# Graph neighbour aggregation, layer normalisation and a gated mixture-of-experts feed-forward

A Trainium2 kernel in raw Bass, and a series of changes to it. Each change is traced through the code, then its result is given.

The kernel aggregates edge-weighted neighbour rows for 3125 nodes, applies a linear layer with residual and normalisation, then a feed-forward network with shared and gated expert parts. The vector engine first prepares statistics, edge positions and window starts, and reduces a set of fault measures to `flag`, which selects a general loop or a fast path. On the fast path the tensor, scalar and vector engines follow lists built by `schedule()`, with some nodes summed from gathered rows and others from loaded edge records. The sync, scalar and GPSIMD queues move data, and matmul results pass through PSUM. The engines are ordered by explicit semaphores, and so are dependent instructions of the vector engine itself.

## The inputs

The reference program's inputs, by name, type and shape:

~~~text
x: float32 [3125, 256]
src: int32 [50000]
dst: int32 [50000]
edge_weight: float32 [50000]
L0_gnn_W: float32 [256, 256]
L0_gnn_b: float32 [256]
L0_ffn_sW1: float32 [256, 256]
L0_ffn_sb1: float32 [256]
L0_ffn_sW2: float32 [256, 128]
L0_ffn_sb2: float32 [128]
L0_ffn_sW3: float32 [128, 256]
L0_ffn_sb3: float32 [256]
L0_ffn_eW1: float32 [4, 256, 128]
L0_ffn_eb1: float32 [4, 128]
L0_ffn_eW2: float32 [4, 128, 64]
L0_ffn_eb2: float32 [4, 64]
L0_ffn_eW3: float32 [4, 64, 256]
L0_ffn_eb3: float32 [4, 256]
L0_ffn_gW: float32 [256, 4]
L0_ffn_gb: float32 [4]
~~~

## The kernel

This version passes the check below. Parts that the changes do not touch are left out, as marked.

~~~python
from collections import namedtuple
from contextlib import ExitStack
import concourse.bass as bass
from concourse import mybir
P = 128
F32 = mybir.dt.float32
I32 = mybir.dt.int32
ALU = mybir.AluOpType
ACT = mybir.ActivationFunctionType
AX_X = mybir.AxisListType.X
LN_EPS = 1e-5
N_NODES, N_EDGES, D = 3125, 50000, 256
KD = D // P
N_TILES = -(-N_NODES // P)
TAIL = N_NODES - (N_TILES - 1) * P
PAIR = 2 * P
N_CHUNKS = -(-N_EDGES // P)
TAIL_EDGES = N_EDGES - (N_CHUNKS - 1) * P
STEP = 8
COLS = 392
E = 4
H1 = 6
GEN = 4
MARGIN = 28
G_TILES = 18
G_NODES = G_TILES * P
G_CHUNKS = -(-(G_NODES + MARGIN) // STEP)
SLOT = 32
TRIPLE = 3
BATCH = 12
QUADS = 3
N_BATCHES = -(-G_CHUNKS // BATCH)
BASES = 4 * N_BATCHES
BELOW = MARGIN
REACH = STEP * (BATCH - 1) + 2 * MARGIN + STEP
RING = 3
KEEP = 6
ROW_SLOTS = RING * BATCH
WIN = 5
HI = N_TILES
GROUP = 4
BLOCK = 16
STEPS_A, STEPS_B, LOOK = 7, 8, 12
THRESH = STEPS_A * STEPS_B
PADDED = 408
FAR = 1.0e6
Unit = namedtuple("Unit", "kind i tile T tok")
GATHERED = [Unit("G", i, 2 * i, 2, PAIR) for i in range(8)]
GATHERED += [Unit("G", 8 + i, 16 + i, 1, P) for i in range(2)]
DENSE = [Unit("D", 0, 18, 2, PAIR), Unit("D", 1, 20, 2, PAIR), Unit("D", 2, 22, 1, P),
         Unit("D", 3, 23, 2, P + TAIL)]
WINDOWS = [-(-u.tok // WIN) for u in DENSE]
LOADED = [-(-n // GROUP) * GROUP for n in WINDOWS]
REC0 = [sum(LOADED[:v]) for v in range(len(DENSE))]
N_WINDOWS = sum(LOADED)
assert N_EDGES == N_NODES * P // STEP and max(WINDOWS) < THRESH
def chunk_at(b, pos):
    order = [TRIPLE * g + i for i in range(TRIPLE) for g in range(4)]
    order = [j for j in order if b * BATCH + j < G_CHUNKS]
    return order[pos]
def batch_size(b):
    return min(BATCH, G_CHUNKS - b * BATCH)
def quad(b, i):
    return [(pos, chunk_at(b, pos)) for pos in range(batch_size(b)) if chunk_at(b, pos) % TRIPLE == i]
def batches_of(u):
    lo, hi = u.tile * P, u.tile * P + u.tok
    step = STEP * BATCH
    return [b for b in range(N_BATCHES) if step * b - BELOW < hi and step * b - BELOW + REACH > lo]
def users_of(b):
    return [u for u in GATHERED if b in batches_of(u)]
GROUPS = [(v, g) for v in range(len(DENSE)) for g in range(-(-WINDOWS[v] // GROUP))]
BLOCKS = [(v, t0, min(BLOCK, LOADED[v] - t0)) for v in range(len(DENSE))
          for t0 in range(0, LOADED[v], BLOCK)]
def block_of(v, g):
    return [(w, t0 // BLOCK) for w, t0, _ in BLOCKS].index((v, g * GROUP // BLOCK))
def schedule():
    orders = {n: [] for n in ("pe", "act", "dve")}
    done, units = {}, []
    now, clock, gather = 33.0, 36.0, {}
    quads = [(b, i) for b in range(N_BATCHES) for i in range(QUADS)]
    for b, i in quads:
        clock += 1.25 * len(quad(b, i))
        gather[b, i] = clock + 3.0
    pieces = []
    for v in range(len(DENSE)):
        pieces += [("build", k) for k, (w, g) in enumerate(GROUPS) if w == v]
        pieces += [("mult", v, h) for h in range(HI)]
    names = ("lin", "turn", "l1a", "l1b", "l1c", "l2", "tgt", "spr", "l3")
    waiting = {"G": list(GATHERED), "D": list(DENSE)}
    open_units, merged = [], []
    def put(engine, at, *item):
        orders[engine].append((at, len(orders[engine]), item))
    def after(item, plus=0.0):
        return done[item] + plus if item in done else 1e9
    def quad_ready(b, i):
        t = gather[b, i]
        if i == 0 and b > 0:
            t = max(t, after(("quad", b - 1, QUADS - 1), 0.9))
        if i == 0 and b >= KEEP:
            t = max([t] + [after(("merge", u)) for u in users_of(b - KEEP)])
        return t
    def data_ready(u):
        if u.kind == "G":
            return after(("quad", batches_of(u)[-1], QUADS - 1), 0.9)
        return after(("mult", u.i, HI - 1), 0.9)
    def start_ready(u):
        t = data_ready(u)
        return max(t, after(("lin", units[-1]), 0.8)) if units else t
    def step_ready(name, u):
        q = units.index(u)
        before = units[q - 1] if q else None
        def free(step, plus):
            return after((step, before), plus) if before else 0.0
        return {"lin": lambda: max(after(("merge", u), 0.9) if u.kind == "G" else 0.0, free("lin", 0.8)),
                "turn": lambda: max(after(("lin", u), 3.6), free("tgt", 0.6)),
                "l1a": lambda: max(after(("turn", u), 0.8), free("l2", 1.3)),
                "l1b": lambda: 0.0,
                "l1c": lambda: after(("l1a", u), 1.0),
                "l2": lambda: after(("l1c", u), 1.0),
                "tgt": lambda: after(("l1a", u), 5.0),
                "spr": lambda: max(after(("tgt", u), 0.6), free("l3", 0.8)),
                "l3": lambda: max(after(("spr", u), 1.0), after(("l2", u), 1.9))}[name]()
    def piece_ready(item):
        if item[0] == "build":
            k = item[1]
            v, g = GROUPS[k]
            t = 16.0 + 0.65 * (REC0[v] + g // 4 * BLOCK + BLOCK)
            t = max(t, after(("build", k - 1), 1.6)) if k else t
            return max(t, after(("mult", v - 1, HI - 1))) if v and g == 0 else t
        _, v, h = item
        if h:
            return 0.0
        t = after(("build", max(k for k, (w, g) in enumerate(GROUPS) if w == v)), 1.0)
        return max(t, after(("lin", DENSE[v - 1]))) if v else t
    def cost(item):
        name = item[0]
        if name in ("quad", "build"):
            return 0.63 if name == "quad" else 1.13
        u = DENSE[item[1]] if name == "mult" else item[1]
        half = u.tok / PAIR
        return {"mult": 0.86 * half, "merge": 0.5 * len(batches_of(u)), "lin": 1.88 * half,
                "turn": 0.65 * half, "l1a": 2.75 * half, "l1b": 1.75 * half, "l1c": 1.75 * half,
                "l2": 1.95 * half, "tgt": 0.35, "spr": 1.15 * half, "l3": 4.5 * half}[name]
    while quads or pieces or open_units or waiting["G"] or waiting["D"]:
        ready = []
        if quads:
            ready.append((quad_ready(*quads[0]), 0, ("quad",) + quads[0]))
        for rank, (u, left) in enumerate(open_units):
            ready.append((step_ready(left[0], u), 2 + rank, (left[0], u)))
        if len(open_units) < 2:
            for u in [waiting[kind][0] for kind in "DG" if waiting[kind]]:
                ready.append((start_ready(u), 1, ("merge" if u.kind == "G" else "lin", u)))
        if pieces:
            ready.append((piece_ready(pieces[0]), 9, pieces[0]))
        now = max(now, min(r[0] for r in ready))
        _, _, item = min((r for r in ready if r[0] <= now), key=lambda r: (r[1], r[0]))
        name, of = item[0], item[1]
        if name == "quad":
            quads.pop(0)
        elif name in ("build", "mult"):
            pieces.pop(0)
        elif of not in units:
            units.append(of)
            waiting[of.kind].pop(0)
            open_units.append((of, list(names if name == "merge" else names[1:])))
        else:
            left = next(l for u, l in open_units if u == of)
            left.pop(0)
            open_units = [(u, l) for u, l in open_units if l]
        begin, now = now, now + cost(item)
        done[item] = now
        put("pe", begin, *item)
        if name == "quad":
            b, i = item[1:]
            if i == 0:
                put("dve", max(after(("quad", b - RING, QUADS - 1), 0.05) if b >= RING else 0.0,
                               begin - 6.0), "select", b)
                put("dve", max([begin - 5.0] + ([done[("merge", u)] + 0.05 for u in users_of(b - KEEP)]
                                                if b >= KEEP else [])), "place", b)
            if i == QUADS - 1:
                put("act", now + 0.1, "windows", b)
        elif name == "build":
            v, g = GROUPS[of]
            if g * GROUP % BLOCK == 0:
                put("dve", max(0.0, begin - 5.5), "records", block_of(v, g))
            put("dve", max(after(("build", of - RING), 0.05) if of >= RING else 0.0, begin - 4.0),
                "onehot", of)
            put("act", now + 0.1, "built", of)
        elif name == "mult":
            if item[2] == HI - 1:
                put("act", now + 0.1, "sums", DENSE[of])
        elif name == "merge":
            put("act", now + 0.1, "sums", of)
        elif name == "lin":
            put("dve", begin - 2.0, "bias", of)
            put("dve", now + 0.1, "residual", of)
            put("act", now + 1.7, "std", of)
            put("dve", now + 2.2, "norm", of)
        elif name == "turn":
            put("act", now + 0.1, "xt", of)
        elif name == "l1a":
            put("dve", begin + 0.5, "route", of)
            put("act", begin + 1.2, "ex", of)
            put("dve", begin + 2.6, "rank", of)
            put("act", now + 0.1, "h1a", of)
            put("act", max(now + 0.2, begin + 3.6), "gex", of)
            put("dve", max(now + 0.3, begin + 4.6), "mix", of)
        elif name == "l1b":
            put("act", max(now + 0.1, done[("l1a", of)] + 0.9), "h1b", of)
        elif name == "l1c":
            put("act", max(now + 0.1, done[("l1a", of)] + 1.5), "h1", of)
        elif name == "l2":
            put("act", now + 0.1, "h2", of)
        elif name == "tgt":
            put("dve", now + 0.1, "turned", of)
        elif name == "spr":
            put("dve", max(now + 0.1, done[("l2", of)] + 1.0), "weigh", of)
        elif name == "l3":
            put("dve", now + 0.1, "finish", of)
    return {e: [item for _, _, item in sorted(o, key=lambda r: r[:2])] for e, o in orders.items()}, units
ORDER, UNITS = schedule()
class WorkingSet:
    pass
def build(nc, x, src, src_tail, dst, dst_tail, nxt, nxt_tail, wgt, wgt_tail, rec, gnn_wt, gnn_b, sw1,
          ew1, b1, sw2, ew2, b2, sw3, ew3, b3, gate_w, gate_b, out, force_general=False):
    table = nc.dram_tensor("normalised_rows", [N_NODES, D], F32)
    assert UNITS[0].tok == PAIR and len(UNITS) == len(GATHERED) + len(DENSE)
    with ExitStack() as ctx:
        def sb(name, shape, dt=F32):
            return ctx.enter_context(nc.sbuf_tensor(name, shape, dt))
        def bank(name):
            return ctx.enter_context(nc.psum_tensor(name, [P, 512], F32))
        def sem(name):
            return ctx.enter_context(nc.semaphore(name))
# ... lines 235 to 337 left out
        agg_ps = ctx.enter_context(nc.psum_tensor("agg_ps", [P, KD, 512], F32))
# ... lines 339 to 342 left out
        def by_half(t):
            return t[:, :].rearrange("p (k n) -> p k n", k=2)
        LG = 0
        MT = P
# ... lines 347 to 413 left out
        N_LOADS = 13
        block = ctx.enter_context(nc.Block())
        def rows_of(unit):
            return [min(unit.tok - t * P, P) for t in range(unit.T)]
        def stores_of(unit):
            return 1 if unit.tok % P == 0 else 2
        def stores_before(n):
            return sum(stores_of(unit) for unit in UNITS[:n])
        def gathered_before(n):
            return sum(unit.kind == "G" for unit in UNITS[:n])
        def rows_wait(b, i):
            return 16 * sum(len(quad(c, i)) for c in range(b % RING, b + 1, RING))
        @block.sync
        def _(sp):
# ... lines 428 to 439 left out
            sp.dma_start(src_all[:, 0:N_CHUNKS - 1], src).then_inc(s_src, 16)
            sp.dma_start(w_all[:, 0:N_CHUNKS - 1], wgt).then_inc(s_wgt, 16)
            def load(dst_ap, src_ap):
                sp.dma_start(dst_ap, src_ap).then_inc(s_w, 16)
            def load_records(i):
                v, t0, n = BLOCKS[i]
                if t0 == 0:
                    sp.wait_ge(s_begin_i, v + 1)
                with sp.Fori(0, n, GROUP) as t:
                    _, begins = nc.values_load_multi_w_load_instructions(
                        begin_i[0:1, v, bass.ds(t + t0, GROUP)], engines=[sp.engine], min_val=0,
                        max_val=N_EDGES - P)
                    for k, at in enumerate(begins):
                        sp.dma_start(records[:, bass.ds(t + (REC0[v] + t0 + k), 1), :].rearrange(
                            "p t c -> p (t c)"), rec[bass.ds(at, P), :]).then_inc(s_records[i], 16)
# ... lines 455 to 468 left out
            def store(n):
                unit = UNITS[n]
                sp.wait_ge(s["y"], n + 1)
                whole, at = unit.tok // P, unit.tile * P
                sp.dma_start(out[at:at + whole * P, :].rearrange("(t p) d -> p t d", p=P),
                             u.y[:, 0:whole, :]).then_inc(s_out, 16)
                if whole < unit.T:
                    sp.dma_start(out[N_NODES - TAIL:N_NODES, :],
                                 u.y[0:TAIL, whole, :]).then_inc(s_out, 16)
# ... lines 478 to 486 left out
            for n in range(stored, len(UNITS)):
                store(n)
            sp.wait_ge(s_out, 16 * stores_before(len(UNITS)))
            for i in range(len(BLOCKS)):
                sp.wait_ge(s_records[i], 16 * BLOCKS[i][2])
        @block.gpsimd
        def _(pool):
# ... lines 494 to 525 left out
            pool.tensor_tensor(away[:, cols], away[:, cols], away[:, cols],
                               ALU.mult).then_inc(s_check, 1)
            pool.wait_ge(s_rel, 1)
            pool.tensor_scalar(shifted[:, :], rel[:, :, :].rearrange("p w t -> p (w t)")[:, 0:G_CHUNKS],
                               (SLOT - 1) / 2, None, ALU.subtract).then_inc(s_check, 1)
            pool.wait_ge(s_check, 6)
            pool.tensor_tensor(shifted[:, :], shifted[:, :], shifted[:, :],
                               ALU.mult).then_inc(s_check, 1)
            pool.wait_ge(s_src, 16 * 2)
            pool.wait_ge(s_table, 16 * len(groups))
            pool.wait_ge(s_flag, 1)
            with pool.If(pool.value_load(flag[0:1, 0:1], min_val=0, max_val=1)):
                with pool.Fori(0, COLS // GEN) as g:
# ... lines 539 to 558 left out
        def _(act):
            last_chunk = slice(N_CHUNKS - 1, N_CHUNKS)
            act.wait_ge(s_pad, 1)
            act.dma_start(dst_i[0:TAIL_EDGES, last_chunk], dst_tail).then_inc(s_edges, 16)
            act.dma_start(w_all[0:TAIL_EDGES, last_chunk], wgt_tail).then_inc(s_wgt, 16)
            act.dma_start(nxt_i[0:TAIL_EDGES, last_chunk], nxt_tail).then_inc(s_nxt, 16)
            act.dma_start(src_all[0:TAIL_EDGES, last_chunk], src_tail).then_inc(s_src, 16)
            def store_table(g):
                t0, n = groups[g]
                act.wait_ge(s_normed, g + 1)
                if n == 4:
                    act.dma_start(table[t0 * P:(t0 + n) * P, :].rearrange("(t p) d -> p t d", p=P),
                                  xn_all[:, t0:t0 + n, :]).then_inc(s_table, 16)
                else:
                    act.dma_start(table[t0 * P:N_NODES, :], xn_all[0:TAIL, t0, :]).then_inc(s_table, 16)
# ... lines 574 to 586 left out
            def copy_windows(b):
                full = P if batch_size(b) == BATCH else SLOT * len(quad(b, 0))
                act.wait_ge(s_used[b % RING * QUADS + QUADS - 1], b // RING + 1)
                if b >= KEEP:
                    act.wait_ge(s_merged, 1 + max(unit.i for unit in users_of(b - KEEP)))
                act.activation(windows[0:full, b % KEEP, :], window_ps[0:full, 0:D],
                               ACT.Copy).then_inc(s_windows, 1)
            def copy_built(k):
                v, g = GROUPS[k]
                n = min(GROUP, WINDOWS[v] - g * GROUP)
                act.wait_ge(s_built, k + 1)
                if v and g == 0:
                    act.wait_ge(s_multiplied, v)
                at = g * GROUP * WIN
                act.activation(
                    dense[:, :, at:at + n * WIN].rearrange("p h (w n) -> p w h n", n=WIN),
                    build_ps[:, 0:n * HI * WIN].rearrange("p (w h n) -> p w h n", w=n, h=HI),
                    ACT.Copy).then_inc(s_build_copied, 1)
            def copy_sums(n):
# ... lines 606 to 612 left out
                if n >= 2:
                    act.wait_ge(s["lin"], n - 1)
                act.activation(sums[n % 2][:, :, 0:unit.tok], by_half(from_ps)[:, :, 0:unit.tok],
                               ACT.Copy).then_inc(s_copied[unit.kind], 1)
            def deviation(q):
                T, n = UNITS[q].T, q + 1
                act.wait_ge(s["var"], n)
                act.activation(u.std[q % 2][:, 0:T], u.mv[q % 2][:, 0:T, 1], ACT.Sqrt,
                               bias=eps[:, :]).then_inc(s["std"], 1)
            def copy_turned(q):
                tok, n = UNITS[q].tok, q + 1
                act.wait_ge(s["turned"], n)
                if q:
                    act.wait_ge(s_l1[2], q)
                act.activation(u.xt[:, :, 0:tok], by_half(u.mid_ps)[:, :, 0:tok],
                               ACT.Copy).then_inc(s["xt"], 1)
            def gates_exp(q):
                T, n = UNITS[q].T, q + 1
                act.wait_ge(s["low"], n)
                act.activation(u.ex[:, 0:T, :], u.low[:, 0:T, :], ACT.Exp).then_inc(s["ex"], 1)
            def weights_exp(q):
                T, n = UNITS[q].T, q + 1
                act.wait_ge(s["glow"], n)
                act.activation(u.gex[:, 0:T, :], u.glow[:, 0:T, :], ACT.Exp).then_inc(s["gex"], 1)
            def relu1(q, k):
                tok, n = UNITS[q].tok, q + 1
                if k == 0 and q:
                    act.wait_ge(s["l2"], q)
                act.wait_ge(s_l1[k], n)
                for m in (2 * k, 2 * k + 1):
                    last = act.activation(u.h1[:, m, 0:tok],
                                          by_half(u.hid_ps[k % 2])[:, m % 2, 0:tok],
                                          ACT.Relu, bias=b1_sb[:, m:m + 1])
                last.then_inc(s[("h1a", "h1b", "h1")[k]], 1)
            def relu2(q):
                tok, n = UNITS[q].tok, q + 1
                act.wait_ge(s["l2"], n)
                if q:
                    act.wait_ge(s["end"], q)
# ... lines 652 to 657 left out
                last.then_inc(s["h2"], 1)
            act.wait_ge(s_flag, 1)
            with act.If(act.value_load(flag[0:1, 0:1], min_val=0, max_val=1)):
                for q in range(len(UNITS)):
# ... lines 662 to 691 left out
        def _(pe):
# ... lines 693 to 702 left out
            pe.transpose(u.mid_ps[0:1, 0:P], fault[:, :], ident[:, :]).then_inc(s_fault_t, 1)
            pe.wait_ge(s_flag, 1)
            def select_quad(b, i):
                if i == 0:
# ... lines 707 to 717 left out
                last.then_inc(s_used[slot], 1)
            def merge(n):
                unit = UNITS[n]
                mine = batches_of(unit)
# ... lines 722 to 738 left out
            def build_group(k):
                v, g = GROUPS[k]
                pe.wait_ge(s_onehot, k + 1)
                if k:
                    pe.wait_ge(s_build_copied, k)
                width = HI * WIN
                for j in range(min(GROUP, WINDOWS[v] - g * GROUP)):
                    last = pe.matmul(build_ps[:, j * width:(j + 1) * width], low_1h[:, k % RING, j, :],
                                     high_node[:, k % RING, j, :, :].rearrange("p h n -> p (h n)"),
                                     start=True, stop=True)
                last.then_inc(s_built, 1)
# ... lines 750 to 762 left out
            def linear(q, ready, count):
# ... lines 764 to 769 left out
                for t, r in enumerate(rows_of(unit)):
                    for k in range(KD):
                        last = pe.matmul(gathered_ps[0:r, t * D:(t + 1) * D],
                                         sums[q % 2][:, k, t * P:t * P + r],
                                         gnn_wt_sb[:, k, :], start=(k == 0), stop=(k == KD - 1))
                last.then_inc(s["lin"], 1)
            def turn(q):
                pe.wait_ge(s["xn"], q + 1)
                if q:
                    pe.wait_ge(s["mixt"], q)
                for t in range(UNITS[q].T):
                    for k in range(KD):
                        last = pe.transpose(u.mid_ps[:, k * PAIR + t * P:k * PAIR + (t + 1) * P],
                                            u.xn[:, t, k * P:(k + 1) * P], ident[:, :])
                last.then_inc(s["turned"], 1)
            def logits(q):
                pe.wait_ge(s["xt"], q + 1)
                for t, r in enumerate(rows_of(UNITS[q])):
                    for k in range(KD):
                        last = pe.matmul(u.mid_ps[0:r, LG + t * E:LG + (t + 1) * E],
                                         u.xt[:, k, t * P:t * P + r], gate_w_sb[:, k, :],
                                         start=(k == 0), stop=(k == KD - 1))
                last.then_inc(s["logits"], 1)
# ... lines 793 to 805 left out
            def layer2(q):
                tok = UNITS[q].tok
                pe.wait_ge(s["h1"], q + 1)
                for k in range(KD):
                    pe.matmul(u.hid_ps[1][:, 0:tok], sw2_sb[:, k, :], u.h1[:, k, 0:tok],
                              start=(k == 0), stop=(k == KD - 1))
                for e in range(E):
                    low = 64 * (e % 2)
                    last = pe.matmul(by_half(u.hid_ps[0])[low:low + 64, e // 2, 0:tok],
                                     ew2_sb[:, e, :], u.h1[:, 2 + e, 0:tok], start=True, stop=True)
                last.then_inc(s["l2"], 1)
            def turn_gates(q):
                pe.wait_ge(s["mix"], q + 1)
                for t in range(UNITS[q].T):
                    last = pe.transpose(u.mid_ps[0:E + 1, MT + t * P:MT + (t + 1) * P],
                                        u.mix[:, t, :], ident[:, :])
                last.then_inc(s["mix_turned"], 1)
            def spread(q):
                tok = UNITS[q].tok
                pe.wait_ge(s["mixt"], q + 1)
                if q:
                    pe.wait_ge(s["y"], q)
                for k in range(2):
                    last = pe.matmul(by_half(u.tok_ps)[:, k, 0:tok], owner[:, k, :],
                                     u.mix_t[:, 0:tok], start=True, stop=True)
                last.then_inc(s["spread"], 1)
            def layer3(q):
                pe.wait_ge(s["mixed"], q + 1)
                for t, r in enumerate(rows_of(UNITS[q])):
                    o = u.tok_ps[0:r, t * D:(t + 1) * D]
                    c = slice(t * P, t * P + r)
                    pe.matmul(o, u.h2[:, 0, c], sw3_sb[:, :], start=True, stop=False)
                    for k in range(2):
                        pe.matmul(o, u.h2[:, 1 + k, c], ew3_sb[:, k, :], start=False, stop=False)
                    last = pe.matmul(o, u.mix_t[:, c], b3_sb[:, :], start=False, stop=True)
                last.then_inc(s["end"], 1)
# ... lines 842 to 867 left out
            with pe.Else():
                for name, what, *more in ORDER["pe"]:
# ... lines 870 to 891 left out
                    elif name == "tgt":
                        turn_gates(q)
                    elif name == "spr":
                        spread(q)
                    else:
                        layer3(q)
        @block.vector
        def _(dve):
# ... lines 900 to 927 left out
            def reciprocals(g):
                t0, n = groups[g]
                r = P if n == 4 else TAIL
                dve.wait_ge(s_std0, g + 1)
                dve.reciprocal(rstd0[0:r, t0:t0 + n], std0[0:r, t0:t0 + n]).then_inc(s_rstd0, 1)
                dve.wait_ge(s_rstd0, g + 1)
                dve.scalar_tensor_tensor(out=shift0[0:r, t0:t0 + n], in0=mv0[0:r, t0:t0 + n, 0],
                                         scalar=-1.0, in1=rstd0[0:r, t0:t0 + n],
                                         op0=ALU.mult, op1=ALU.mult).then_inc(s_shift0, 1)
            def edge_floats():
                dve.wait_ge(s_edges, 16 * 2)
                dve.tensor_copy(dst_f[:, 0:N_CHUNKS], dst_i[:, 0:N_CHUNKS]).then_inc(s_edge, 1)
                dve.wait_ge(s_const, 3)
                dve.tensor_scalar(steps5[:, :], iota[:, 0:THRESH], float(WIN), None,
                                  ALU.mult).then_inc(s_steps5, 1)
            def count_smaller(v):
                first = DENSE[v].tile * P
                if v:
                    dve.wait_ge(s_smaller_n, v)
# ... lines 947 to 949 left out
                dve.tensor_scalar(thresholds[:, :], steps5[:, :], float(first), None,
                                  ALU.add).then_inc(s_smaller, 1)
                dve.wait_ge(s_smaller, 2 * v + 1)
                cols = dst_f[:, first // STEP - 4:PADDED]
                banded = bass.AP(cols.tensor, cols.offset,
                                 [list(cols.ap[0]), [STEPS_A * 0 + 5, STEPS_A], [0, STEPS_B], [1, LOOK]])
                limits = thresholds[:, :].rearrange("p (a b) -> p a b", a=STEPS_A).unsqueeze(3)
                dve.tensor_tensor(smaller[:, :, :].rearrange("p (a b) i -> p a b i", a=STEPS_A), banded,
                                  limits.to_broadcast([P, STEPS_A, STEPS_B, LOOK]),
                                  ALU.is_lt).then_inc(s_smaller, 1)
                dve.wait_ge(s_smaller, 2 * v + 2)
                dve.tensor_reduce(smaller_n[:, v, :], smaller[:, :, :], AX_X,
                                  ALU.add).then_inc(s_smaller_n, 1)
            def begin_windows(v):
                first = DENSE[v].tile * P
                skipped = float(P * (first // STEP - 4))
                dve.wait_ge(s_counted, v + 1)
                if v:
                    dve.wait_ge(s_begin, 4 * v)
                dve.scalar_tensor_tensor(
                    out=begin_f[:, v, :].rearrange("p (a b) -> p a b", a=STEPS_A),
                    in0=iota[:, 0:STEPS_A].unsqueeze(2).to_broadcast([P, STEPS_A, STEPS_B]),
                    scalar=float(P * 5),
                    in1=u.hid_ps[v % 2][:, v * THRESH:(v + 1) * THRESH].rearrange(
                        "p (a b) -> p a b", a=STEPS_A),
                    op0=ALU.mult, op1=ALU.add).then_inc(s_begin, 1)
                dve.wait_ge(s_begin, 4 * v + 1)
                dve.tensor_scalar(begin_i[:, v, :], begin_f[:, v, :], skipped, float(N_EDGES - P),
                                  ALU.add, ALU.min).then_inc(s_begin_i, 1)
                n = WINDOWS[v]
                dve.tensor_tensor(begin_d[:, 0:n], begin_f[:, v, 1:n + 1], begin_f[:, v, 0:n],
                                  ALU.subtract).then_inc(s_begin, 1)
                dve.wait_ge(s_begin, 4 * v + 2)
                dve.tensor_scalar(begin_d[:, 0:n], begin_d[:, 0:n], float(P), None,
                                  ALU.subtract).then_inc(s_begin, 1)
                dve.wait_ge(s_begin, 4 * v + 3)
                dve.tensor_reduce(faults[:, 3 + v:4 + v], begin_d[:, 0:n], AX_X,
                                  ALU.max).then_inc(s_begin, 1)
            def edge_places():
                dve.wait_ge(s_base, 1)
                dve.tensor_tensor(rel[:, :, :], dst_f[:, 0:BASES * TRIPLE].rearrange(
                    "p (w t) -> p w t", t=TRIPLE),
                    u.tok_ps[:, 0:BASES].unsqueeze(2).to_broadcast([P, BASES, TRIPLE]),
                    ALU.subtract).then_inc(s_rel, 1)
                for g in range(4):
# ... lines 995 to 997 left out
                        float(BELOW - SLOT * g), ALU.add, ALU.add)
                last.then_inc(s_posn, 1)
                dve.wait_ge(s_posn, 1)
                dve.scalar_tensor_tensor(out=posn[:, :], in0=iota[:, 0:N_BATCHES],
                                         scalar=-float(STEP * BATCH), in1=posn[:, :],
                                         op0=ALU.mult, op1=ALU.add).then_inc(s_posn, 1)
            def edge_faults():
                dve.wait_ge(s_check, 7)
                dve.tensor_reduce(faults[:, 0:1], away[:, 0:N_CHUNKS], AX_X, ALU.max)
                dve.tensor_reduce(faults[:, 1:2], shifted[:, :], AX_X, ALU.max)
                dve.tensor_reduce(faults[:, 2:3], wrong[:, 0:N_CHUNKS], AX_X,
                                  ALU.max).then_inc(s_faults, 1)
                dve.wait_ge(s_faults, 1)
                dve.tensor_scalar(faults[:, 0:1], faults[:, 0:1], (MARGIN + 3.5) ** 2, None, ALU.subtract)
                dve.tensor_scalar(faults[:, 1:2], faults[:, 1:2], ((SLOT - 1) / 2) ** 2, None,
                                  ALU.subtract).then_inc(s_faults, 1)
            def choose_path():
                dve.wait_ge(s_faults, 2)
                dve.wait_ge(s_begin, 4 * len(DENSE))
                dve.tensor_reduce(fault[:, :], faults[:, :], AX_X, ALU.max).then_inc(s_fault, 1)
                dve.wait_ge(s_fault_t, 1)
                dve.tensor_reduce(worst[:, :], u.mid_ps[0:1, 0:P], AX_X, ALU.max).then_inc(s_worst, 1)
                dve.wait_ge(s_worst, 1)
                dve.tensor_scalar(flag[:, :], worst[:, :], -1.0e9 if force_general else 0.25, None,
                                  ALU.is_gt).then_inc(s_flag, 1)
            statistics(0)
            edge_floats()
            count_smaller(0)
            statistics(1)
            reciprocals(0)
            begin_windows(0)
            statistics(2)
            reciprocals(1)
            edge_places()
            statistics(3)
            reciprocals(2)
            count_smaller(1)
            statistics(4)
            reciprocals(3)
            begin_windows(1)
            statistics(5)
            reciprocals(4)
            count_smaller(2)
            statistics(6)
            reciprocals(5)
            reciprocals(6)
            count_smaller(3)
            begin_windows(2)
            edge_faults()
            begin_windows(3)
            choose_path()
            def selectors(b):
                if b >= RING:
                    for i in range(QUADS):
                        dve.wait_ge(s_used[b % RING * QUADS + i], b // RING)
                n = batch_size(b)
                c = slice(b * BATCH, b * BATCH + n)
                chosen = select[:, b % RING, 0:n, :]
                shape = [P, n, SLOT]
                dve.tensor_tensor(chosen, iota[:, 0:SLOT].unsqueeze(1).to_broadcast(shape),
                                  rel[:, :, :].rearrange("p w t -> p (w t)")[:, c].unsqueeze(
                                      2).to_broadcast(shape), ALU.is_equal).then_inc(s_match, 1)
                dve.wait_ge(s_match, b + 1)
                dve.tensor_tensor(chosen, chosen, w_all[:, c].unsqueeze(2).to_broadcast(shape),
                                  ALU.mult).then_inc(s_select, 1)
            def placement(b):
                if b >= KEEP:
                    dve.wait_ge(s_merged, 1 + max(unit.i for unit in users_of(b - KEEP)))
                if b == 0:
                    dve.wait_ge(s_posn, 2)
                dve.tensor_scalar(place[:, b % KEEP, :], iota[:, :], posn[:, b:b + 1], None,
                                  ALU.is_equal).then_inc(s_place, 1)
            def split_records(i):
                v, t0, n = BLOCKS[i]
                c = slice(REC0[v] + t0, REC0[v] + t0 + n)
                dve.wait_ge(s_records[i], 16 * n)
                dve.tensor_scalar(hi_i[:, c], records[:, c, 0], 7, None,
# ... lines 1075 to 1082 left out
                dve.wait_ge(s_split, 4 * i + 3)
                dve.scalar_tensor_tensor(out=wn_f[:, c], in0=wn_f[:, c], scalar=float(DENSE[v].tile * P),
                                         in1=steps5[:, t0:t0 + n], op0=ALU.subtract,
                                         op1=ALU.subtract).then_inc(s_parts, 1)
            def onehots(k):
                v, g = GROUPS[k]
                n = min(GROUP, WINDOWS[v] - g * GROUP)
                c = slice(REC0[v] + g * GROUP, REC0[v] + g * GROUP + n)
                r = k % RING
                if k >= RING:
# ... lines 1093 to 1102 left out
                dve.tensor_tensor(node, node, records[:, c, 2].bitcast(F32).unsqueeze(2).to_broadcast(
                    [P, n, WIN]), ALU.mult).then_inc(s_node_1h, 1)
                dve.tensor_tensor(low, iota[:, 0:P].unsqueeze(1).to_broadcast([P, n, P]),
                                  lo_f[:, c].unsqueeze(2).to_broadcast([P, n, P]), ALU.is_equal)
                dve.wait_ge(s_node_1h, k + 1)
                both = [P, n, HI, WIN]
                dve.tensor_tensor(high_node[:, r, 0:n, :, :], high.unsqueeze(3).to_broadcast(both),
                                  node.unsqueeze(2).to_broadcast(both), ALU.mult).then_inc(s_onehot, 1)
            def add_bias(q):
                unit = UNITS[q]
                if q == 0:
                    dve.wait_ge(s_w, 16 * N_LOADS)
                    dve.wait_ge(s_normed, len(groups))
                xq = x_sb[:, unit.tile:unit.tile + unit.T, :]
                dve.tensor_tensor(xq, xq, gnn_b_sb[:, :].unsqueeze(1).to_broadcast([P, unit.T, D]),
                                  ALU.add).then_inc(s_resid, 1)
            def residual(q):
                unit, T, n = UNITS[q], UNITS[q].T, q + 1
                dve.wait_ge(s_resid, n)
                dve.wait_ge(s["lin"], n)
                if q >= 2:
                    dve.wait_ge(s["xn"], q - 1)
# ... lines 1125 to 1147 left out
            def wide(v, T):
                return v[:, 0:T].unsqueeze(2).to_broadcast([P, T, E])
            def route(q):
                T, n = UNITS[q].T, q + 1
                R = slice(0, P), slice(0, T)
# ... lines 1153 to 1162 left out
            def rank(q):
                T, n = UNITS[q].T, q + 1
                R = slice(0, P), slice(0, T)
# ... lines 1166 to 1170 left out
                dve.wait_ge(s["inv"], n)
                dve.tensor_tensor(u.gate[R], u.ex[R], wide(u.inv, T), ALU.mult).then_inc(s["gate"], 1)
                dve.wait_ge(s["gate"], n)
                dve.tensor_reduce(u.gtop[R], u.gate[R], AX_X, ALU.max).then_inc(s["gtop"], 1)
# ... lines 1175 to 1182 left out
                dve.tensor_tensor(u.tied[R], u.tied[R],
                                  before[:, :, :].unsqueeze(1).to_broadcast(two),
                                  ALU.mult).then_inc(s["tied_before"], 1)
                dve.wait_ge(s["tied_before"], n)
                dve.tensor_tensor(u.ahead[R], u.ahead[R], u.tied[R],
# ... lines 1188 to 1190 left out
            def mix(q):
                T, n = UNITS[q].T, q + 1
                R = slice(0, P), slice(0, T)
                dve.wait_ge(s["rank"], n)
                dve.wait_ge(s["gex"], n)
                dve.scalar_tensor_tensor(out=u.kept[R], in0=u.rank[R], scalar=1.5, in1=u.gex[R],
                                         op0=ALU.is_lt, op1=ALU.mult).then_inc(s["kept"], 1)
                dve.wait_ge(s["kept"], n)
                dve.tensor_reduce(u.ktotal[R], u.kept[R], AX_X, ALU.add).then_inc(s["ktotal"], 1)
# ... lines 1200 to 1204 left out
                dve.tensor_tensor(u.mix[:, 0:T, 0:E], u.kept[R], wide(u.kinv, T),
                                  ALU.mult).then_inc(s["mix"], 1)
            def keep_turned(q):
                tok = UNITS[q].tok
                dve.wait_ge(s["mix_turned"], q + 1)
                if q:
                    dve.wait_ge(s["end"], q)
                dve.tensor_copy(u.mix_t[:, 0:tok], u.mid_ps[0:E + 1, MT:MT + tok]
                                ).then_inc(s["mixt"], 1)
            def weigh(q):
                tok = UNITS[q].tok
                dve.wait_ge(s["h2"], q + 1)
                dve.wait_ge(s["spread"], q + 1)
                dve.tensor_tensor(u.h2[:, 1:3, 0:tok], u.h2[:, 1:3, 0:tok],
                                  by_half(u.tok_ps)[:, :, 0:tok], ALU.mult).then_inc(s["mixed"], 1)
            def finish(q):
                T = UNITS[q].T
                dve.wait_ge(s["end"], q + 1)
                if q:
                    dve.wait_ge(s_out, 16 * stores_before(q))
                dve.tensor_tensor(u.y[:, 0:T, :], by_half(u.tok_ps)[:, 0:T, :], u.x1[q % 2][:, 0:T, :],
                                  ALU.add).then_inc(s["y"], 1)
            def fetch_sums(q):
                unit = UNITS[q]
                if q >= 2:
                    dve.wait_ge(s["lin"], q - 1)
                at = unit.tile * P
                dve.tensor_copy(sums[q % 2][:, :, 0:unit.tok],
                                agg_all[:, :, at:at + unit.tok]).then_inc(s_combined, 1)
            dve.wait_ge(s_wgt, 16 * 2)
            dve.wait_ge(s_flag, 1)
            with dve.If(dve.value_load(flag[0:1, 0:1], min_val=0, max_val=1)):
                dve.wait_ge(s_src, 16 * 2)
                dve.wait_ge(s_table, 16 * len(groups))
                dve.memset(agg_all[:, :, :], 0.0).then_inc(s_gen_add, 1)
                with dve.Fori(0, COLS // GEN) as g:
                    dve.wait_ge(s_gen_add, g * N_TILES + 1)
                    c = bass.ds(g * GEN, GEN)
                    dve.tensor_copy(w_now[:, :], w_all[:, c])
                    dve.tensor_copy(rel_now[:, :], dst_f[:, c]).then_inc(s_gen_rel, 1)
                    dve.tensor_copy(src_now[:, :], src_all[:, c]).then_inc(s_gen_idx, 1)
                    with dve.Fori(0, N_TILES) as t:
                        step = g * N_TILES + t + 1
                        dve.wait_ge(s_gen_rel, g * (N_TILES + 1) + t + 1)
                        dve.wait_ge(s_gen_add, step)
                        for j in range(GEN):
                            last = dve.tensor_scalar(gen_select[:, j, :], iota[:, 0:P],
                                                     rel_now[:, j:j + 1], w_now[:, j:j + 1],
                                                     ALU.is_equal, ALU.mult)
                        last.then_inc(s_gen_sel, 1)
                        dve.wait_ge(s_gen_sel, step)
# ... lines 1256 to 1261 left out
                dve.wait_ge(s_gen_add, (COLS // GEN) * N_TILES + 1)
                for q in range(len(UNITS)):
                    fetch_sums(q)
                    add_bias(q)
# ... lines 1266 to 1302 left out
def kernel(x, src, dst, edge_weight, L0_gnn_W, L0_gnn_b, L0_ffn_sW1, L0_ffn_sb1, L0_ffn_sW2,
# ... lines 1304 to 1308 left out
    def chunks(a):
        a = np.asarray(a)
        whole = (N_CHUNKS - 1) * P
        return a[:whole].reshape(N_CHUNKS - 1, P).T, a[whole:].reshape(TAIL_EDGES, 1)
    def row(a):
        return np.asarray(a).reshape(1, -1)
# ... lines 1315 to 1332 left out
    for name, a in zip(names, laid):
        a = np.ascontiguousarray(a)
        arrays[f"in_{name}"] = a
        args.append(nc.dram_tensor(f"in_{name}", a.shape, mybir.dt.from_np(a.dtype),
                                   kind="ExternalInput").ap())
    out = nc.dram_tensor("out", (N_NODES, D), F32, kind="ExternalOutput").ap()
# ... lines 1339 to 1341 left out
~~~

## The check

Each version is built for the chip and then run in the instruction-level simulator with its race detector on. The run must end, and the outputs must be finite and agree with the reference within bounds. A version can fail by a data race (a PSUM bank conflict among them), a semaphore race, a deadlock, NaN or inf, wrong values, a read of memory that it has not written, or a refusal by the build. The simulator fills memory that was never written with NaN and refuses most reads of bytes that still belong to an earlier tile.

## Change 1, to the kernel above

This one passes the check and is taken as given; later changes start from it.

~~~diff
--- before.py
+++ after.py
@@ -1050,6 +1050,8 @@
                 if b >= RING:
                     for i in range(QUADS):
                         dve.wait_ge(s_used[b % RING * QUADS + i], b // RING)
+                elif b == 0:
+                    dve.wait_ge(s_wgt, 16 * 2)
                 n = batch_size(b)
                 c = slice(b * BATCH, b * BATCH + n)
                 chosen = select[:, b % RING, 0:n, :]
@@ -1231,7 +1233,6 @@
                 at = unit.tile * P
                 dve.tensor_copy(sums[q % 2][:, :, 0:unit.tok],
                                 agg_all[:, :, at:at + unit.tok]).then_inc(s_combined, 1)
-            dve.wait_ge(s_wgt, 16 * 2)
             dve.wait_ge(s_flag, 1)
             with dve.If(dve.value_load(flag[0:1, 0:1], min_val=0, max_val=1)):
                 dve.wait_ge(s_src, 16 * 2)
~~~

## Change 2, on top of change 1

~~~diff
--- before.py
+++ after.py
@@ -1013,7 +1013,6 @@
                                   ALU.subtract).then_inc(s_faults, 1)
             def choose_path():
                 dve.wait_ge(s_faults, 2)
-                dve.wait_ge(s_begin, 4 * len(DENSE))
                 dve.tensor_reduce(fault[:, :], faults[:, :], AX_X, ALU.max).then_inc(s_fault, 1)
                 dve.wait_ge(s_fault_t, 1)
                 dve.tensor_reduce(worst[:, :], u.mid_ps[0:1, 0:P], AX_X, ALU.max).then_inc(s_worst, 1)
~~~

The change removes from `choose_path` the wait for `s_begin` to reach `4 * len(DENSE)` before `faults` is reduced into `fault`. Two things are to be checked: whether the columns of `faults` written by `edge_faults` and the earlier `begin_windows` calls are complete at that reduction, and whether the column written by `begin_windows(3)` is complete there too.

`edge_faults` writes columns 0 to 2 of `faults`, and its last `tensor_scalar` raises `s_faults` to 2, for which `choose_path` still waits. Each `begin_windows` call adds four to `s_begin`, the fourth from the reduction into `faults[:, 3 + v:4 + v]`. `begin_windows(3)` enters through `dve.wait_ge(s_begin, 4 * v)`, which needs 12, so columns 3, 4 and 5 are complete before it goes on. All these columns are ready.

Column 6 comes from `begin_windows(3)`, called after `edge_faults()`. The last wait in that call is `4 * v + 3`, or 15; the reduction behind it writes column 6 and carries the sixteenth increment. `choose_path` follows at once. Its one remaining wait before reading `faults[:, :]` is on `s_faults`, whose second increment belongs to an instruction issued before column 6 was started.

So the reduction into `fault` reads column 6 with no wait on its writer. The Trainium skill's VectorE page holds that program order on this engine is no data-visibility fence, so the read races with the write.

Verdict: it fails with a data race.

Result: the version failed with a data race.

~~~text
RaceCondition: Single-core race (core 0)
READ(faults) without proper synchronization with prior op WRITE(faults) which is DVE instruction #125, but this READ is only synchronized with DVE instructions through #124.
Prior Instruction I-6096 : DVE TensorReduce wait:S[s_begin]>=15 out=[dt.float32@faults_set+6:[[8, 128], [1, 1]]] in=[dt.float32@begin_d_set:[[56, 128], [1, 37]]] op=AluOpType.max axis=AxisListType.X  update:S[s_begin]++1
Current Instruction I-6098 : DVE TensorReduce wait:S[s_faults]>=2 out=[dt.float32@fault_set:[[1, 128], [1, 1]]] in=[dt.float32@faults_set:[[8, 128], [1, 8]]] op=AluOpType.max axis=AxisListType.X  update:S[s_fault]++1
~~~

## Change 3, on top of change 1

~~~diff
--- before.py
+++ after.py
@@ -1233,7 +1233,6 @@
                 at = unit.tile * P
                 dve.tensor_copy(sums[q % 2][:, :, 0:unit.tok],
                                 agg_all[:, :, at:at + unit.tok]).then_inc(s_combined, 1)
-            dve.wait_ge(s_flag, 1)
             with dve.If(dve.value_load(flag[0:1, 0:1], min_val=0, max_val=1)):
                 dve.wait_ge(s_src, 16 * 2)
                 dve.wait_ge(s_table, 16 * len(groups))
~~~

The change removes the vector engine's wait on `s_flag` just before it loads `flag` to choose a branch. Two things are to be checked: whether the write of `flag` by the `tensor_scalar` in `choose_path` is complete when `dve.value_load` reads it, and whether the vector engine takes the same branch as the other engines that load `flag`.

The `tensor_scalar` that ends `choose_path` writes `flag[:, :]` and raises `s_flag` to 1. It starts only after `dve.wait_ge(s_worst, 1)`. Between the call `choose_path()` and `dve.value_load(flag[0:1, 0:1], min_val=0, max_val=1)` the printed lines are function bodies, which issue nothing there. The load therefore follows the write directly, with no wait on `s_flag` between them.

Both belong to the vector engine's stream, but being issued first is not being complete. The Trainium skill's VectorE page says that the flush between instructions does not make a same-engine read after write safe, because it is not a data-visibility fence. The load of `flag` can run before the write has landed, which is a race.

`pool.wait_ge(s_flag, 1)`, `act.wait_ge(s_flag, 1)` and `pe.wait_ge(s_flag, 1)` remain, so those engines pass their waits only with the final value written. The vector engine may load something else and enter the other arm, with waits that its partners do not serve. The unordered read of `flag` comes before any such mismatch.

Verdict: it fails with a data race.

Result: the version failed with a data race.

~~~text
RaceCondition: Single-core race (core 0)
READ(flag) without proper synchronization with prior op WRITE(flag) which is DVE instruction #128, but this READ is only synchronized with DVE instructions through #127.
Prior Instruction I-6103 : DVE TensorScalarPtr wait:S[s_worst]>=1 out=[dt.int32@flag_set:[[1, 1], [1, 1]]] in=[dt.float32@worst_set:[[1, 1], [1, 1]], 0.25] op0=AluOpType.is_gt reverse0=False op1=AluOpType.bypass reverse1=False apply_transpose=False is_tensor_scalar_addr=False is_scalar_tensor_tensor=False is_tensor_tensor_scan=False negate_second_output=False  update:S[s_flag]++1
Current Instruction I-6105 : DVE TensorLoad out=[R[DVE_tmp_load_flag_6104]] in=[dt.int32@flag_set:[[1, 1], [1, 1]]] 
~~~

## Change 4, on top of change 1

~~~diff
--- before.py
+++ after.py
@@ -965,7 +965,7 @@
                 skipped = float(P * (first // STEP - 4))
                 dve.wait_ge(s_counted, v + 1)
                 if v:
-                    dve.wait_ge(s_begin, 4 * v)
+                    dve.wait_ge(s_begin, 3 * v)
                 dve.scalar_tensor_tensor(
                     out=begin_f[:, v, :].rearrange("p (a b) -> p a b", a=STEPS_A),
                     in0=iota[:, 0:STEPS_A].unsqueeze(2).to_broadcast([P, STEPS_A, STEPS_B]),
~~~

The change lowers the `s_begin` wait at the start of `begin_windows` for later units from `4 * v` to `3 * v`. Two things are to be checked: whether `begin_d` is overwritten only after the previous unit's `tensor_reduce` has read it, and whether the later wait for `4 * v + 1` still implies that this unit's write of `begin_f[:, v, :]` is complete.

`begin_d` is written by the `tensor_tensor` with `ALU.subtract`, which stands after `dve.wait_ge(s_begin, 4 * v + 1)`. Each call adds four to `s_begin`, so the earlier calls supply 4v and this call's `scalar_tensor_tensor` supplies one more. No further increment is issued before that wait, so reaching 4v + 1 takes every one of them, including the one from the previous unit's `tensor_reduce`. `begin_d` is overwritten only after that reduction has read it.

The same count settles `begin_f[:, v, :]`: its writer supplies the last of the 4v + 1 increments, so the `tensor_scalar` and the subtraction read a finished slice.

The weaker entry wait lets only the `scalar_tensor_tensor` start sooner. The previous call has already waited for its third increment, so just its reduction can be unfinished. That reduction reads `begin_d` and writes one column of `faults`; the early instruction writes `begin_f[:, v, :]`, 56 columns of its own, and touches neither. Its PSUM input is still guarded by `dve.wait_ge(s_counted, v + 1)`. The final wait in `choose_path` still sees 16.

Verdict: it passes the check.

Result: the version passed the check.
